# Second score piece moved from the TensorE transposes to the DMA transpose, with the pipeline schedule, adjacency loads and output chain re-timed

A Trainium2 kernel in raw Bass, reviewed for correctness before it was run.

## The reference

~~~python
import numpy as np
import jax
import jax.numpy as jnp
def _softmax(x, axis=-1):
    return jax.nn.softmax(x, axis=axis)
def _gelu(x):
    return jax.nn.gelu(x, approximate=True)
def _silu(x):
    return jax.nn.silu(x)
def _sigmoid(x):
    return jax.nn.sigmoid(x)
def _layernorm(x, axis=-1, eps=1e-05):
    m = jnp.mean(x, axis=axis, keepdims=True)
    v = jnp.var(x, axis=axis, keepdims=True)
    return (x - m) / jnp.sqrt(v + eps)
def _scatter_add(tgt, idx, src, axis=0):
    return tgt.at[idx].add(src)
def _segment_sum(src, seg, n):
    return jax.ops.segment_sum(src, seg, n)
kernel_name = 'mk_adj_resnorm_d1_adj_r2_4f5836'
def setup_inputs(seed: int=0):
    np.random.seed(seed)
    _w = jnp.asarray
    def _rec_inputs():
        import jax
        import jax.numpy as jnp
        _gk = jax.random.key(seed)
        x = -0.0005207 + 1.001 * jax.random.normal(jax.random.fold_in(_gk, 1), (4096, 128), jnp.float32)
        _a = jax.random.bernoulli(jax.random.fold_in(_gk, 2), 0.000976562, (4096, 4096))
        _a = jnp.logical_or(_a, jnp.swapaxes(_a, -1, -2))
        _a = jnp.logical_or(_a, jnp.eye(4096, dtype=bool))
        adj = _a.astype(jnp.int32)
        return (x, adj)
    x, adj = _rec_inputs()
    def _L0_gnn_setup():
        import math
        import jax, jax.numpy as jnp
        import numpy as np
        N = 4096
        F_IN = 128
        F_OUT = 128
        key = jax.random.key(seed)
        ks = jax.random.split(key, 9)
        s = 1.0 / math.sqrt(F_IN)
        return {'x': jax.random.normal(ks[0], (N, F_IN), dtype=jnp.float32), 'adj': jax.random.randint(ks[1], (N, N), 0, 2, dtype=jnp.int32), 'Wq': jax.random.uniform(ks[2], (F_OUT, F_IN), jnp.float32, -s, s), 'bq': jax.random.uniform(ks[3], (F_OUT,), jnp.float32, -s, s), 'Wk': jax.random.uniform(ks[4], (F_OUT, F_IN), jnp.float32, -s, s), 'bk': jax.random.uniform(ks[5], (F_OUT,), jnp.float32, -s, s), 'Wv': jax.random.uniform(ks[6], (F_OUT, F_IN), jnp.float32, -s, s), 'bv': jax.random.uniform(ks[7], (F_OUT,), jnp.float32, -s, s)}
    _L0_gnn_all = _L0_gnn_setup()
    _L0_gnn_in = {k: v for k, v in _L0_gnn_all.items() if k in ('Wq', 'bq', 'Wk', 'bk', 'Wv', 'bv')}
    del _L0_gnn_all
    return {'x': x, 'adj': adj, 'L0_gnn_Wq': _L0_gnn_in['Wq'], 'L0_gnn_bq': _L0_gnn_in['bq'], 'L0_gnn_Wk': _L0_gnn_in['Wk'], 'L0_gnn_bk': _L0_gnn_in['bk'], 'L0_gnn_Wv': _L0_gnn_in['Wv'], 'L0_gnn_bv': _L0_gnn_in['bv']}
def reference(x, adj, L0_gnn_Wq, L0_gnn_bq, L0_gnn_Wk, L0_gnn_bk, L0_gnn_Wv, L0_gnn_bv):
    import jax
    import jax.numpy as jnp
    def _L0_gnn_ref(x, adj, Wq, bq, Wk, bk, Wv, bv):
        import math
        import jax, jax.numpy as jnp
        import numpy as np
        N = 4096
        F_IN = 128
        F_OUT = 128
        q = x @ Wq.T + bq
        k = x @ Wk.T + bk
        v = x @ Wv.T + bv
        d = q.shape[-1]
        scores = q @ k.T / jnp.sqrt(jnp.asarray(d, q.dtype))
        neg = jnp.asarray(-9000000000000000.0, scores.dtype)
        scores = jnp.where(adj > 0, scores, neg)
        attention = jax.nn.softmax(scores, axis=-1)
        att = attention @ v
        return jax.nn.elu(att)
    x = _layernorm(x + _L0_gnn_ref(x, adj, L0_gnn_Wq, L0_gnn_bq, L0_gnn_Wk, L0_gnn_bk, L0_gnn_Wv, L0_gnn_bv), axis=-1)
    return x
_drawn_inputs = setup_inputs
def setup_inputs(seed=0):
    import zlib
    import numpy as np
    out = dict(_drawn_inputs(seed))
    spreads = {}
    factors = {'L0_gnn_bq': 8.0, 'L0_gnn_bk': 8.0}
    for name, (base, spread) in spreads.items():
        noise = np.random.default_rng([zlib.crc32(name.encode()), seed]).standard_normal(out[name].shape)
        drawn = base * np.exp(spread * noise) if base else spread * noise
        out[name] = jnp.asarray(drawn.astype(out[name].dtype))
    for name, factor in factors.items():
        out[name] = (out[name] * factor).astype(out[name].dtype)
    return out
~~~

## The kernel before

This version passed the check below.

~~~python
import math
from contextlib import ExitStack
import concourse.bass as bass
from concourse import mybir
ALU = mybir.AluOpType
ACT = mybir.ActivationFunctionType
AX_X = mybir.AxisListType.X
F32 = mybir.dt.float32
F16 = mybir.dt.float16
I32 = mybir.dt.int32
P = 128
STEPS = 8
BANK = 512
PIECE = 2 * BANK
MASKED = -9000000000000000.0
EPS = 1e-5
LOG_P_SCALE = 15.0 * math.log(2.0)
DMA_COLS = (PIECE,)
BY_DMA = len(DMA_COLS)
FIRST_PE = sum(DMA_COLS) // BANK
PE_GROUPS = STEPS - FIRST_PE
T_AT = {2: 4, 3: 5, 4: 6, 5: 7, 6: 8, 7: 9}
PV_ORDER = (2, 3, 4, 5, 6, 0, 7, 1)
POOL_OPS = 11
HAS_ATT, HAS_Y, HAS_MEAN = 2, 5, 6
def attention_kernel(nc, x, adj, wq, bq, wk, bk, wv, bv, out):
    N, D = x.shape
    TILES = N // P
    PIECES = N // PIECE
    BLOCKS = BANK // P
    SCALE = float(D) ** -0.5
    VW = 2 * D + 2
    assert D == P and N == STEPS * BANK and TILES % 2 == 0
    with ExitStack() as ctx:
        def sb(name, shape, dt):
            return ctx.enter_context(nc.sbuf_tensor(name, shape, dt))
        def psum(name, shape):
            return ctx.enter_context(nc.psum_tensor(name, shape, F32))
        def sem(name):
            return ctx.enter_context(nc.semaphore(name))
        ps_scores = [psum(f"ps_scores{n}", [P, PIECE]) for n in range(2)]
        ps_t = [psum(f"ps_t{n}", [P, BANK]) for n in range(2)]
        ps_out = [psum(f"ps_out{n}", [P, BANK]) for n in range(2)]
        x_rows = sb("x_rows", [P, TILES, D], F32)
        x_t = sb("x_t", [P, N], F32)
        w_rows = sb("w_rows", [P, 3, D], F32)
        w_t = sb("w_t", [P, 3, D], F32)
        b_cols = sb("b_cols", [P, 2], F32)
        bv_rows = sb("bv_rows", [P, D], F32)
        ident = sb("ident", [P, P], F32)
        q_hi = sb("q_hi", [P, N], F16)
        q_lo = sb("q_lo", [P, N], F16)
        k_hi = sb("k_hi", [P, N], F16)
        k_lo = sb("k_lo", [P, N], F16)
        v_parts = sb("v_parts", [P, TILES, VW], F16)
        v_sb = sb("v_sb", [P, 2, BLOCKS, D], F32)
        adj_sb = [sb(f"adj{n}", [P, N], I32) for n in range(2)]
        mask_sb = [a[:, :].bitcast(F32) for a in adj_sb]
        s_sb = [sb(f"scores{n}", [P, N], F32) for n in range(2)]
        max_parts = sb("max_parts", [P, 2, PIECES], F32)
        neg_max = sb("neg_max", [P, 2], F32)
        p_hi = sb("p_hi", [P, PE_GROUPS, BANK], F16)
        p_lo = sb("p_lo", [P, PE_GROUPS, BANK], F16)
        p_rows = [sb(f"p_rows{c}", [P, 2 * DMA_COLS[c]], F16) for c in range(BY_DMA)]
        p_turned = [[sb(f"p_turned{c}_{n}", [P, 2 * DMA_COLS[c] // P, P], F16) for n in range(2)] for c in range(BY_DMA)]
        max_raw = sb("max_raw", [P, 2], F32)
        recip = sb("recip", [P, 2], F32)
        att2 = sb("att2", [P, 2, 2 * D], F32)
        att_sum = sb("att_sum", [P, 2, D], F32)
        att = sb("att", [P, 2, D], F32)
        neg = sb("neg", [P, 2, D], F32)
        pos = sb("pos", [P, 2, D], F32)
        exp_neg = sb("exp_neg", [P, 2, D], F32)
        res = sb("res", [P, 2, D], F32)
        y = sb("y", [P, 2, D], F32)
        act_junk = sb("act_junk", [P, D], F32)
        y_sum = sb("y_sum", [P, 2], F32)
        neg_mean = sb("neg_mean", [P, 2], F32)
        sq_sum = sb("sq_sum", [P, 2], F32)
        var = sb("var", [P, 2], F32)
        rstd = sb("rstd", [P, 2], F32)
        stat_consts = sb("stat_consts", [P, 5], F32)
        expm1 = sb("expm1", [P, 2, D], F32)
        var_eps = sb("var_eps", [P, 2], F32)
        centred = sb("centred", [P, 2, D], F32)
        y_out = sb("y_out", [P, 2, D], F32)
        w_in = sem("w_in")
        b_in = sem("b_in")
        bv_in = sem("bv_in")
        x_in = [sem(f"x_in{n}") for n in range(4)]
        consts_set = sem("consts_set")
        ident_set = sem("ident_set")
        wt_ready = sem("wt_ready")
        wt_copied = sem("wt_copied")
        xt_ready = sem("xt_ready")
        xt_copied = sem("xt_copied")
        proj_ready = sem("proj_ready")
        proj_hi = sem("proj_hi")
        proj_lo = sem("proj_lo")
        v_ready = sem("v_ready")
        v_copied = sem("v_copied")
        v_lo = sem("v_lo")
        adj_in = [[sem(f"adj_in{n}_{c}") for c in range(PIECES)] for n in range(2)]
        mask_ready = sem("mask_ready")
        scores_ready = sem("scores_ready")
        masked_ready = sem("masked_ready")
        max_found = sem("max_found")
        max_ready = sem("max_ready")
        exp_done = sem("exp_done")
        pt_ready = sem("pt_ready")
        phi_ready = sem("phi_ready")
        plo_ready = sem("plo_ready")
        masking_begun = sem("masking_begun")
        turn_begun = sem("turn_begun")
        rows_hi = sem("rows_hi")
        rows_lo = sem("rows_lo")
        turned = [sem(f"turned{c}") for c in range(BY_DMA)]
        pv_done = sem("pv_done")
        recip_ready = sem("recip_ready")
        att_ready = sem("att_ready")
        relu_ready = sem("relu_ready")
        expneg_ready = sem("expneg_ready")
        ysum_ready = sem("ysum_ready")
        sqsum_ready = sem("sqsum_ready")
        pool_done = sem("pool_done")
        stored = [sem(f"stored{n}") for n in range(2)]
        x_tiled = x.rearrange("(t p) d -> p t d", p=P)
        adj_tiled = adj.rearrange("(t p) m -> t p m", p=P)
        out_tiled = out.rearrange("(t p) d -> t p d", p=P)
        XQ = TILES // 4
        def ps_xt(g):
            return ps_scores[g // 2 % 2][:, g % 2 * BANK:(g % 2 + 1) * BANK]
        ps_proj = ps_t + ps_out
        proj = [("q", 0, 3)] + [("k", g, g % 4) for g in range(STEPS)]
        AHEAD = len(proj)
        proj += [("q", g, g % 2) for g in range(1, STEPS)]
        def q_at(t):
            return [AHEAD + t - 4] if 0 <= t - 4 < STEPS - 1 else []
        def v_at(t):
            return [t - 1] if 0 <= t - 1 < STEPS else []
        def user_before(n):
            return max([m + 1 for m in range(n) if proj[m][2] == proj[n][2]], default=0)
        def last_user(bank):
            return 1 + max(n for n, p in enumerate(proj) if p[2] == bank)
        def ps_v(g):
            return ps_out[g % 2]
        def pv_count(i, g):
            return STEPS * i + PV_ORDER.index(g) + 1
        def exp_count(i, c):
            return PIECES * i + c + 1
        def bank_of(s, g):
            return (PE_GROUPS * s + g - FIRST_PE) % 2
        block = ctx.enter_context(nc.Block())
        @block.sync
        def _(sp):
            for n in range(4):
                if n == 1:
                    sp.dma_start(w_rows[:, 1, :], wk).then_inc(w_in, 16)
                    sp.dma_start(w_rows[:, 0, :], wq).then_inc(w_in, 16)
                    sp.dma_start(w_rows[:, 2, :], wv).then_inc(w_in, 16)
                sp.dma_start(x_rows[:, n * XQ:(n + 1) * XQ, :], x_tiled[:, n * XQ:(n + 1) * XQ, :]).then_inc(x_in[n], 16)
            def load_piece(i, slot, c, first):
                if not first:
                    sp.wait_ge(masked_ready, PIECES * (i - 2) + c + 1)
                cols = slice(c * PIECE, (c + 1) * PIECE)
                sp.dma_start(adj_sb[slot][:, cols], adj_tiled[i, :, cols]).then_inc(adj_in[slot][c], 16)
            def load(i, slot):
                for c in range(PIECES):
                    load_piece(i, slot, c, True)
            def store(i, slot):
                sp.wait_ge(pool_done, POOL_OPS * (i + 1))
                sp.dma_start(out_tiled[i], y_out[:, slot, :]).then_inc(stored[slot], 16)
            def turn(i, s, c):
                sp.wait_ge(rows_lo, BY_DMA * i + c + 1)
                sp.sem_inc(turn_begun, 1)
                sp.dma_start_transpose(p_turned[c][s][:, :, :], p_rows[c][:, :]).then_inc(turned[c], 16)
            def period(p, n, head=True, turns=True, stores=True, loads=True):
                if head:
                    load_piece(p + 1, 1 - n, 3, False)
                if stores:
                    store(p - 4, n)
                if loads:
                    load_piece(p + 2, n, 0, False)
                if loads:
                    load_piece(p + 2, n, 1, False)
                if turns:
                    turn(p - 1, 1 - n, 0)
                if loads:
                    load_piece(p + 2, n, 2, False)
            load(0, 0)
            load(1, 1)
            period(0, 0, head=False, turns=False, stores=False)
            period(1, 1, stores=False)
            period(2, 0, stores=False)
            period(3, 1, stores=False)
            with sp.Fori(2, TILES // 2 - 1) as pair:
                for n in range(2):
                    period(2 * pair + n, n)
            period(TILES - 2, 0, loads=False)
            period(TILES - 1, 1, head=False, loads=False)
            period(TILES, 0, head=False, loads=False)
            period(TILES + 1, 1, head=False, turns=False, loads=False)
            for i in range(TILES - 2, TILES):
                store(i, i % 2)
            for n in range(2):
                sp.wait_ge(stored[n], 16 * (TILES // 2))
        @block.gpsimd
        def _(pool):
            nc.gpsimd.memset(ident[:, :], 0.0).then_inc(consts_set, 1)
            for n, value in enumerate((-1.0 / D, 1.0 / D, EPS, -0.5, -1.0)):
                nc.gpsimd.memset(stat_consts[:, n:n + 1], value).then_inc(consts_set, 1)
            nc.gpsimd.memset(v_parts[:, :, 2 * D:VW], 1.0).then_inc(consts_set, 1)
            pool.wait_ge(consts_set, 7)
            nc.gpsimd.affine_select(out=ident[:, :], in_=ident[:, :], compare_op=ALU.not_equal, fill=1.0,
                                    base=0, pattern=[[-1, P]], channel_multiplier=1).then_inc(ident_set, 1)
            for g in range(STEPS):
                rows = slice(g * BLOCKS, (g + 1) * BLOCKS)
                pool.wait_ge(v_copied, 2 * g + 2)
                nc.gpsimd.tensor_tensor(v_parts[:, rows, 0:D], v_sb[:, g % 2], v_parts[:, rows, D:2 * D],
                                        ALU.subtract).then_inc(v_lo, 1)
            def low_rows(i, s, c):
                pool.wait_ge(rows_hi, BY_DMA * i + c + 1)
                w = DMA_COLS[c]
                nc.gpsimd.tensor_tensor(p_rows[c][:, w:], s_sb[s][:, c * PIECE:c * PIECE + w], p_rows[c][:, 0:w],
                                        ALU.subtract).then_inc(rows_lo, 1)
            def finish_y(i, s, first):
                base = POOL_OPS * i
                if not first:
                    pool.wait_ge(stored[s], 8 * (i - s))
                pool.wait_ge(att_ready, i + 1)
                nc.gpsimd.tensor_tensor(att_sum[:, s, :], att2[:, s, 0:D], att2[:, s, D:2 * D], ALU.add).then_inc(pool_done, 1)
                pool.wait_ge(pool_done, base + 1)
                nc.gpsimd.tensor_tensor(att[:, s, :], att_sum[:, s, :], bv_rows[:, :], ALU.add).then_inc(pool_done, 1)
                pool.wait_ge(relu_ready, 2 * i + 1)
                nc.gpsimd.tensor_tensor(res[:, s, :], pos[:, s, :], x_rows[:, bass.ds(i, 1), :], ALU.add).then_inc(pool_done, 1)
                pool.wait_ge(expneg_ready, i + 1)
                nc.gpsimd.tensor_tensor(expm1[:, s, :], exp_neg[:, s, :], stat_consts[:, 4:5].to_broadcast([P, D]),
                                        ALU.add).then_inc(pool_done, 1)
                pool.wait_ge(pool_done, base + 4)
                nc.gpsimd.tensor_tensor(y[:, s, :], res[:, s, :], expm1[:, s, :], ALU.add).then_inc(pool_done, 1)
            def finish_norm(i, s):
                one = slice(s, s + 1)
                base = POOL_OPS * i
                pool.wait_ge(ysum_ready, i + 1)
                nc.gpsimd.tensor_tensor(neg_mean[:, one], y_sum[:, one], stat_consts[:, 0:1], ALU.mult).then_inc(pool_done, 1)
                pool.wait_ge(pool_done, base + 6)
                nc.gpsimd.tensor_tensor(centred[:, s, :], y[:, s, :], neg_mean[:, one].to_broadcast([P, D]),
                                        ALU.add).then_inc(pool_done, 1)
                pool.wait_ge(sqsum_ready, i + 1)
                nc.gpsimd.tensor_tensor(var[:, one], sq_sum[:, one], stat_consts[:, 1:2], ALU.mult).then_inc(pool_done, 1)
                pool.wait_ge(pool_done, base + 8)
                nc.gpsimd.tensor_tensor(var_eps[:, one], var[:, one], stat_consts[:, 2:3], ALU.add).then_inc(pool_done, 1)
                pool.wait_ge(pool_done, base + 9)
                nc.gpsimd.tensor_tensor(rstd[:, one], var_eps[:, one], stat_consts[:, 3:4], ALU.pow).then_inc(pool_done, 1)
                pool.wait_ge(pool_done, base + 10)
                nc.gpsimd.tensor_tensor(y_out[:, s, :], centred[:, s, :], rstd[:, one].to_broadcast([P, D]),
                                        ALU.mult).then_inc(pool_done, 1)
            def period(p, n, has_rows=True, has_end=True, first=False):
                if has_end:
                    finish_y(p - 3, 1 - n, first)
                if has_rows:
                    low_rows(p - 1, 1 - n, 0)
                if has_end:
                    finish_norm(p - 3, 1 - n)
            period(1, 1, has_end=False)
            period(2, 0, has_end=False)
            pool.wait_ge(bv_in, 16)
            period(3, 1, first=True)
            period(4, 0, first=True)
            period(5, 1)
            with pool.Fori(3, TILES // 2) as pair:
                for n in range(2):
                    period(2 * pair + n, n)
            period(TILES, 0)
            period(TILES + 1, 1, has_rows=False)
            period(TILES + 2, 0, has_rows=False)
        @block.scalar
        def _(act):
            act.dma_start(b_cols[:, 0:1], bq.rearrange("(p a) -> p a", a=1)).then_inc(b_in, 16)
            act.dma_start(b_cols[:, 1:2], bk.rearrange("(p a) -> p a", a=1)).then_inc(b_in, 16)
            act.dma_start(bv_rows[:, :], bv.rearrange("(a d) -> a d", a=1).to_broadcast([P, D])).then_inc(bv_in, 16)
            def copy_x(g):
                act.wait_ge(xt_ready, g + 1)
                nc.scalar.activation(x_t[:, g * BANK:(g + 1) * BANK], ps_xt(g), ACT.Copy).then_inc(xt_copied, 1)
            def high_of_projection(n):
                which, g, bank = proj[n]
                cols = slice(g * BANK, (g + 1) * BANK)
                act.wait_ge(proj_ready, n + 1)
                if which == "k":
                    ins = nc.scalar.activation(k_hi[:, cols], ps_proj[bank][:, :], ACT.Identity, bias=b_cols[:, 1:2])
                else:
                    ins = nc.scalar.activation(q_hi[:, cols], ps_proj[bank][:, :], ACT.Identity, bias=b_cols[:, 0:1])
                ins.then_inc(proj_hi, 1)
            def copy_v(g):
                act.wait_ge(v_ready, g + 1)
                if g >= 2:
                    act.wait_ge(v_lo, g - 1)
                v = ps_v(g)[:, :].rearrange("p (b d) -> p b d", d=D)
                nc.scalar.activation(v_sb[:, g % 2], v, ACT.Copy).then_inc(v_copied, 1)
                nc.scalar.activation(v_parts[:, g * BLOCKS:(g + 1) * BLOCKS, D:2 * D], v, ACT.Copy).then_inc(v_copied, 1)
            copy_x(0)
            copy_x(1)
            act.wait_ge(wt_ready, 1)
            nc.scalar.activation(w_t[:, :, :], ps_t[0][:, 0:3 * D].rearrange("p (n d) -> p n d", d=D), ACT.Copy).then_inc(wt_copied, 1)
            act.wait_ge(b_in, 16 * 2)
            for g in range(2, STEPS + 2):
                if g < STEPS:
                    copy_x(g)
                if g == 2:
                    high_of_projection(0)
                high_of_projection(g - 1)
            def exp_piece(i, s, c):
                if c == 0:
                    act.wait_ge(max_ready, i + 1)
                cols = slice(c * PIECE, (c + 1) * PIECE)
                nc.scalar.activation(s_sb[s][:, cols], s_sb[s][:, cols], ACT.Exp,
                                     bias=neg_max[:, s:s + 1]).then_inc(exp_done, 1)
            def high_part(i, s, g, first):
                k = g - FIRST_PE
                act.wait_ge(pt_ready, PE_GROUPS * i + k + 1)
                if not first:
                    act.wait_ge(pv_done, pv_count(i - 1, g))
                nc.scalar.activation(p_hi[:, k, :], ps_t[bank_of(s, g)][:, :], ACT.Copy).then_inc(phi_ready, 1)
            def high_rows(i, s, c, first):
                w = DMA_COLS[c]
                act.wait_ge(exp_done, exp_count(i, c))
                if not first:
                    act.wait_ge(turned[c], 16 * i)
                nc.scalar.activation(p_rows[c][:, 0:w], s_sb[s][:, c * PIECE:c * PIECE + w], ACT.Copy).then_inc(rows_hi, 1)
            def attention(i, s):
                act.wait_ge(recip_ready, i + 1)
                nc.scalar.activation(att2[:, s, :], ps_out[s][:, 0:2 * D], ACT.Copy, scale=recip[:, s:s + 1]).then_inc(att_ready, 1)
            def elu_exp(i, s):
                act.wait_ge(pool_done, POOL_OPS * i + HAS_ATT)
                nc.scalar.activation(pos[:, s, :], att[:, s, :], ACT.Relu).then_inc(relu_ready, 1)
                nc.scalar.activation(neg[:, s, :], att[:, s, :], ACT.Relu, scale=-1.0).then_inc(relu_ready, 1)
                act.wait_ge(relu_ready, 2 * i + 2)
                nc.scalar.activation(exp_neg[:, s, :], neg[:, s, :], ACT.Exp, scale=-1.0).then_inc(expneg_ready, 1)
            def row_sum(i, s):
                act.wait_ge(pool_done, POOL_OPS * i + HAS_Y)
                nc.scalar.activation(act_junk[:, :], y[:, s, :], ACT.Copy, accum_out=y_sum[:, s:s + 1]).then_inc(ysum_ready, 1)
            def square_sum(i, s):
                act.wait_ge(pool_done, POOL_OPS * i + HAS_MEAN)
                nc.scalar.activation(act_junk[:, :], y[:, s, :], ACT.Square, bias=neg_mean[:, s:s + 1],
                                     accum_out=sq_sum[:, s:s + 1]).then_inc(sqsum_ready, 1)
            def period(p, n, has_1=True, has_2=True, has_3=True, warm=True):
                for j in range(STEPS):
                    if not warm:
                        for g in v_at(STEPS * p + j):
                            copy_v(g)
                        for m in q_at(STEPS * p + j):
                            high_of_projection(m)
                    if j == 0 and has_3:
                        attention(p - 3, 1 - n)
                    for g in range(FIRST_PE, STEPS):
                        if T_AT[g] + 1 == j + STEPS and has_2:
                            high_part(p - 2, n, g, not warm and p == 2)
                        if T_AT[g] + 1 == j and has_1:
                            high_part(p - 1, 1 - n, g, not warm and p == 1)
                    if j == 2 and has_1:
                        high_rows(p - 1, 1 - n, 0, not warm and p == 1)
                    if j % 2 == 1 and has_1:
                        exp_piece(p - 1, 1 - n, j // 2)
                    if j == 2 and has_3:
                        elu_exp(p - 3, 1 - n)
                    if j == 4 and has_3:
                        row_sum(p - 3, 1 - n)
                    if j == 6 and has_3:
                        square_sum(p - 3, 1 - n)
            period(0, 0, has_1=False, has_2=False, has_3=False, warm=False)
            period(1, 1, has_2=False, has_3=False, warm=False)
            period(2, 0, has_3=False, warm=False)
            period(3, 1)
            with act.Fori(2, TILES // 2) as pair:
                for n in range(2):
                    period(2 * pair + n, n)
            period(TILES, 0)
            period(TILES + 1, 1, has_1=False)
            period(TILES + 2, 0, has_1=False, has_2=False)
        @block.vector
        def _(dve):
            def low_of_projection(n):
                which, g, bank = proj[n]
                cols = slice(g * BANK, (g + 1) * BANK)
                dve.wait_ge(proj_hi, n + 1)
                if which == "k":
                    ins = nc.vector.scalar_tensor_tensor(out=k_lo[:, cols], in0=ps_proj[bank][:, :], scalar=b_cols[:, 1:2],
                                                         in1=k_hi[:, cols], op0=ALU.add, op1=ALU.subtract)
                else:
                    ins = nc.vector.scalar_tensor_tensor(out=q_lo[:, cols], in0=ps_proj[bank][:, :], scalar=b_cols[:, 0:1],
                                                         in1=q_hi[:, cols], op0=ALU.add, op1=ALU.subtract)
                ins.then_inc(proj_lo, 1)
            def mask_piece(i, s, c):
                cols = slice(c * PIECE, (c + 1) * PIECE)
                dve.wait_ge(adj_in[s][c], 8 * (i - s) + 16)
                nc.vector.tensor_scalar(mask_sb[s][:, cols], adj_sb[s][:, cols], 0.0, MASKED / SCALE,
                                        ALU.is_le, ALU.mult).then_inc(mask_ready, 1)
            def masked_piece(i, s, c, first):
                cols = slice(c * PIECE, (c + 1) * PIECE)
                if not first:
                    if c < BY_DMA:
                        dve.wait_ge(rows_lo, BY_DMA * (i - 2) + c + 1)
                    if 2 * c + 1 >= FIRST_PE:
                        dve.wait_ge(pt_ready, PE_GROUPS * (i - 2) + 2 * c + 2 - FIRST_PE)
                dve.wait_ge(mask_ready, PIECES * i + c + 1)
                dve.wait_ge(scores_ready, PIECES * i + c + 1)
                dve.sem_inc(masking_begun, 1)
                nc.vector.tensor_tensor_reduce(out=s_sb[s][:, cols], in0=ps_scores[c % 2][:, :], in1=mask_sb[s][:, cols],
                                               scale=SCALE, scalar=-3.0e38, op0=ALU.add, op1=ALU.max,
                                               accum_out=max_parts[:, s, c:c + 1]).then_inc(masked_ready, 1)
            def row_max(i, s):
                dve.wait_ge(masked_ready, PIECES * (i + 1))
                nc.vector.tensor_reduce(max_raw[:, s:s + 1], max_parts[:, s, :], AX_X, ALU.max,
                                        negate=True).then_inc(max_found, 1)
                dve.wait_ge(max_found, i + 1)
                nc.vector.tensor_scalar(neg_max[:, s:s + 1], max_raw[:, s:s + 1], LOG_P_SCALE, None,
                                        ALU.add).then_inc(max_ready, 1)
            def low_part(i, s, g):
                k = g - FIRST_PE
                dve.wait_ge(phi_ready, PE_GROUPS * i + k + 1)
                nc.vector.tensor_tensor(p_lo[:, k, :], ps_t[bank_of(s, g)][:, :], p_hi[:, k, :],
                                        ALU.subtract).then_inc(plo_ready, 1)
            def reciprocal(i, s):
                dve.wait_ge(pv_done, STEPS * (i + 1))
                nc.vector.reciprocal(recip[:, s:s + 1], ps_out[s][:, 2 * D:2 * D + 1]).then_inc(recip_ready, 1)
            def period(p, n, has_scores=True, has_1=True, has_2=True, warm=True, makes_mask=True):
                for j in range(STEPS):
                    if not warm:
                        for m in q_at(STEPS * p + j):
                            low_of_projection(m)
                    for g in range(FIRST_PE, STEPS):
                        if T_AT[g] + 1 == j + STEPS and has_2:
                            low_part(p - 2, n, g)
                        if T_AT[g] + 1 == j and has_1:
                            low_part(p - 1, 1 - n, g)
                    if j == 7 and has_2:
                        reciprocal(p - 2, n)
                    if j % 2 == 1 and has_scores:
                        masked_piece(p, n, j // 2, not warm and p < 2)
                        if makes_mask:
                            mask_piece(p + 1, 1 - n, j // 2)
                    if j == 7 and has_scores:
                        row_max(p, n)
            for n in range(AHEAD):
                low_of_projection(n)
                if n >= AHEAD - PIECES:
                    mask_piece(0, 0, n - AHEAD + PIECES)
            period(0, 0, has_1=False, has_2=False, warm=False)
            period(1, 1, has_2=False, warm=False)
            with dve.Fori(1, TILES // 2 - 1) as pair:
                for n in range(2):
                    period(2 * pair + n, n)
            period(TILES - 2, 0)
            period(TILES - 1, 1, makes_mask=False)
            period(TILES, 0, has_scores=False)
            period(TILES + 1, 1, has_scores=False, has_1=False)
        @block.tensor
        def _(pe):
            def project(n):
                which, g, bank = proj[n]
                if user_before(n):
                    pe.wait_ge(proj_lo, user_before(n))
                nc.tensor.matmul(ps_proj[bank][:, :], w_t[:, "qk".index(which), :], x_t[:, g * BANK:(g + 1) * BANK],
                                 start=True, stop=True).then_inc(proj_ready, 1)
            def project_v(g):
                if g < 2:
                    pe.wait_ge(proj_lo, last_user(2 + g))
                else:
                    pe.wait_ge(v_copied, 2 * g - 2)
                for b in range(BLOCKS):
                    t = g * BLOCKS + b
                    last = nc.tensor.matmul(ps_v(g)[:, b * D:(b + 1) * D], x_t[:, t * P:(t + 1) * P], w_t[:, 2, :],
                                            start=True, stop=True)
                last.then_inc(v_ready, 1)
            def transpose_x(g):
                if g % 2 == 0:
                    pe.wait_ge(x_in[g // 2], 16)
                if g >= 4:
                    pe.wait_ge(xt_copied, g - 3)
                for b in range(BLOCKS):
                    last = nc.tensor.transpose(ps_xt(g)[:, b * P:(b + 1) * P], x_rows[:, g * BLOCKS + b, :], ident[:, :])
                last.then_inc(xt_ready, 1)
            pe.wait_ge(ident_set, 1)
            transpose_x(0)
            transpose_x(1)
            pe.wait_ge(w_in, 16 * 3)
            for n in range(3):
                last = nc.tensor.transpose(ps_t[0][:, n * D:(n + 1) * D], w_rows[:, n, :], ident[:, :])
            last.then_inc(wt_ready, 1)
            for g in range(2, STEPS + 2):
                if g < STEPS:
                    transpose_x(g)
                if g == 2:
                    pe.wait_ge(wt_copied, 1)
                    pe.wait_ge(xt_copied, 1)
                    project(0)
                pe.wait_ge(xt_copied, g - 1)
                project(g - 1)
            def scores(i, j, first):
                c = j // 2
                place = ps_scores[c % 2][:, j % 2 * BANK:(j % 2 + 1) * BANK]
                cols = slice(j * BANK, (j + 1) * BANK)
                rows = bass.ds(i * P, P)
                if j % 2 == 0 and not (first and c < 2):
                    pe.wait_ge(masked_ready, PIECES * i + c - 1)
                if first:
                    pe.wait_ge(proj_lo, j + 2)
                nc.tensor.matmul(place, q_hi[:, rows], k_hi[:, cols], start=True, stop=False)
                nc.tensor.matmul(place, q_hi[:, rows], k_lo[:, cols], start=False, stop=False)
                last = nc.tensor.matmul(place, q_lo[:, rows], k_hi[:, cols], start=False, stop=True)
                if j % 2 == 1:
                    last.then_inc(scores_ready, 1)
            def transposes(i, s, g, first):
                k = g - FIRST_PE
                bank = bank_of(s, g)
                pe.wait_ge(exp_done, exp_count(i, g // 2))
                if first and k < 2:
                    pe.wait_ge(proj_lo, last_user(bank))
                else:
                    pe.wait_ge(plo_ready, PE_GROUPS * i + k - 1)
                for b in range(BLOCKS):
                    kb = g * BLOCKS + b
                    last = nc.tensor.transpose(ps_t[bank][:, b * P:(b + 1) * P], s_sb[s][:, kb * P:(kb + 1) * P], ident[:, :])
                last.then_inc(pt_ready, 1)
            def values(i, s, g, first):
                if g >= FIRST_PE:
                    pe.wait_ge(plo_ready, PE_GROUPS * i + g - FIRST_PE + 1)
                elif g % 2 == 0 or pv_count(0, g - 1) > pv_count(0, g):
                    pe.wait_ge(turned[g // 2], 16 * i + 16)
                if g == PV_ORDER[0] and not first:
                    pe.wait_ge(att_ready, i - 1)
                if first:
                    pe.wait_ge(v_copied, 2 * STEPS)
                    pe.wait_ge(v_lo, STEPS)
                for b in range(BLOCKS):
                    k = g * BLOCKS + b
                    if g >= FIRST_PE:
                        high = p_hi[:, g - FIRST_PE, b * P:(b + 1) * P]
                        low = p_lo[:, g - FIRST_PE, b * P:(b + 1) * P]
                    else:
                        high = p_turned[g // 2][s][:, g % 2 * BLOCKS + b, :]
                        low = p_turned[g // 2][s][:, DMA_COLS[g // 2] // P + g % 2 * BLOCKS + b, :]
                    nc.tensor.matmul(ps_out[s][:, 0:2 * D + 1], high, v_parts[:, k, 0:2 * D + 1],
                                     start=(g == PV_ORDER[0] and b == 0), stop=False)
                    last = nc.tensor.matmul(ps_out[s][:, D:2 * D + 1], low, v_parts[:, k, D:2 * D + 1],
                                            start=False, stop=(g == PV_ORDER[-1] and b == BLOCKS - 1))
                last.then_inc(pv_done, 1)
            def period(p, n, has_scores=True, has_1=True, has_2=True, warm=True):
                for j in range(STEPS):
                    if has_scores:
                        scores(p, j, not warm and p == 0)
                    if not warm:
                        for g in v_at(STEPS * p + j):
                            project_v(g)
                        for m in q_at(STEPS * p + j):
                            project(m)
                    for g in range(FIRST_PE, STEPS):
                        if T_AT[g] == j + STEPS and has_2:
                            transposes(p - 2, n, g, False)
                        if T_AT[g] == j and has_1:
                            transposes(p - 1, 1 - n, g, not warm)
                    if j < 7 and has_2:
                        values(p - 2, n, PV_ORDER[j + 1], False)
                    if j == 7 and has_1:
                        values(p - 1, 1 - n, PV_ORDER[0], not warm)
            period(0, 0, has_1=False, has_2=False, warm=False)
            period(1, 1, has_2=False, warm=False)
            pe.wait_ge(proj_lo, len(proj))
            pe.wait_ge(v_lo, STEPS)
            period(2, 0)
            period(3, 1)
            with pe.Fori(2, TILES // 2) as pair:
                for n in range(2):
                    period(2 * pair + n, n)
            period(TILES, 0, has_scores=False)
            period(TILES + 1, 1, has_scores=False, has_1=False)
_INS = ["x", "adj", "L0_gnn_Wq", "L0_gnn_bq", "L0_gnn_Wk", "L0_gnn_bk", "L0_gnn_Wv", "L0_gnn_bv"]
def kernel(**inputs):
    import numpy as _np
    import concourse.bacc as _bacc
    from concourse.bass_utils import run_bass_kernel_spmd as _run
    nc = _bacc.Bacc("TRN2", target_bir_lowering=False, num_devices=1)
    arrays, args = {}, []
    for name in _INS:
        a = _np.ascontiguousarray(inputs[name])
        arrays[f"in_{name}_dram"] = a
        args.append(nc.dram_tensor(f"in_{name}_dram", a.shape, mybir.dt.from_np(a.dtype), kind="ExternalInput").ap())
    out = nc.dram_tensor("out_0_dram", inputs["x"].shape, F32, kind="ExternalOutput").ap()
    attention_kernel(nc, *args, out)
    r = _run(nc, [arrays], core_ids=[0])
    return r.results[0]["out_0_dram"]
~~~

## The change

The kernel is masked attention with ELU, residual and layer norm over 32 row tiles, software-pipelined across five engines with hand-placed semaphores. This version sends two of the four 1024-column probability pieces through the DMA transpose, so TensorE transposes only groups 4 to 7. Adjacency now arrives in two halves per tile instead of four pieces, and the mask for piece 3 is built one period later. The value products of a tile fill one whole period in a new order, and the Pool and ScalarE tail work is spread around the two low-part subtractions.

~~~diff
--- before.py
+++ after.py
@@ -14,14 +14,14 @@
 PIECE = 2 * BANK
 MASKED = -9000000000000000.0
 EPS = 1e-5
 LOG_P_SCALE = 15.0 * math.log(2.0)
-DMA_COLS = (PIECE,)
+DMA_COLS = (PIECE, PIECE)
 BY_DMA = len(DMA_COLS)
 FIRST_PE = sum(DMA_COLS) // BANK
 PE_GROUPS = STEPS - FIRST_PE
-T_AT = {2: 4, 3: 5, 4: 6, 5: 7, 6: 8, 7: 9}
-PV_ORDER = (2, 3, 4, 5, 6, 0, 7, 1)
+T_AT = {4: 6, 5: 7, 6: 8, 7: 10}
+PV_ORDER = (4, 5, 6, 0, 1, 7, 2, 3)
 POOL_OPS = 11
 HAS_ATT, HAS_Y, HAS_MEAN = 2, 5, 6
 def attention_kernel(nc, x, adj, wq, bq, wk, bk, wv, bv, out):
     N, D = x.shape
@@ -99,9 +99,9 @@
         proj_lo = sem("proj_lo")
         v_ready = sem("v_ready")
         v_copied = sem("v_copied")
         v_lo = sem("v_lo")
-        adj_in = [[sem(f"adj_in{n}_{c}") for c in range(PIECES)] for n in range(2)]
+        adj_in = [[sem(f"adj_in{n}_{h}") for h in range(2)] for n in range(2)]
         mask_ready = sem("mask_ready")
         scores_ready = sem("scores_ready")
         masked_ready = sem("masked_ready")
         max_found = sem("max_found")
@@ -158,49 +158,47 @@
                     sp.dma_start(w_rows[:, 1, :], wk).then_inc(w_in, 16)
                     sp.dma_start(w_rows[:, 0, :], wq).then_inc(w_in, 16)
                     sp.dma_start(w_rows[:, 2, :], wv).then_inc(w_in, 16)
                 sp.dma_start(x_rows[:, n * XQ:(n + 1) * XQ, :], x_tiled[:, n * XQ:(n + 1) * XQ, :]).then_inc(x_in[n], 16)
-            def load_piece(i, slot, c, first):
+            def load_half(i, slot, h, first):
                 if not first:
-                    sp.wait_ge(masked_ready, PIECES * (i - 2) + c + 1)
-                cols = slice(c * PIECE, (c + 1) * PIECE)
-                sp.dma_start(adj_sb[slot][:, cols], adj_tiled[i, :, cols]).then_inc(adj_in[slot][c], 16)
+                    sp.wait_ge(masked_ready, PIECES * (i - 2) + 2 * h + 2)
+                cols = slice(2 * h * PIECE, 2 * (h + 1) * PIECE)
+                sp.dma_start(adj_sb[slot][:, cols], adj_tiled[i, :, cols]).then_inc(adj_in[slot][h], 16)
             def load(i, slot):
-                for c in range(PIECES):
-                    load_piece(i, slot, c, True)
+                for h in range(2):
+                    load_half(i, slot, h, True)
             def store(i, slot):
                 sp.wait_ge(pool_done, POOL_OPS * (i + 1))
                 sp.dma_start(out_tiled[i], y_out[:, slot, :]).then_inc(stored[slot], 16)
             def turn(i, s, c):
                 sp.wait_ge(rows_lo, BY_DMA * i + c + 1)
                 sp.sem_inc(turn_begun, 1)
                 sp.dma_start_transpose(p_turned[c][s][:, :, :], p_rows[c][:, :]).then_inc(turned[c], 16)
-            def period(p, n, head=True, turns=True, stores=True, loads=True):
+            def period(p, n, head=True, turns_0=True, turns_1=True, stores=True, loads=True):
+                if turns_1:
+                    turn(p - 2, n, 1)
                 if head:
-                    load_piece(p + 1, 1 - n, 3, False)
+                    load_half(p + 1, 1 - n, 1, False)
                 if stores:
                     store(p - 4, n)
-                if loads:
-                    load_piece(p + 2, n, 0, False)
-                if loads:
-                    load_piece(p + 2, n, 1, False)
-                if turns:
+                if turns_0:
                     turn(p - 1, 1 - n, 0)
                 if loads:
-                    load_piece(p + 2, n, 2, False)
+                    load_half(p + 2, n, 0, False)
             load(0, 0)
             load(1, 1)
-            period(0, 0, head=False, turns=False, stores=False)
-            period(1, 1, stores=False)
+            period(0, 0, head=False, turns_0=False, turns_1=False, stores=False)
+            period(1, 1, turns_1=False, stores=False)
             period(2, 0, stores=False)
             period(3, 1, stores=False)
             with sp.Fori(2, TILES // 2 - 1) as pair:
                 for n in range(2):
                     period(2 * pair + n, n)
             period(TILES - 2, 0, loads=False)
             period(TILES - 1, 1, head=False, loads=False)
             period(TILES, 0, head=False, loads=False)
-            period(TILES + 1, 1, head=False, turns=False, loads=False)
+            period(TILES + 1, 1, head=False, turns_0=False, loads=False)
             for i in range(TILES - 2, TILES):
                 store(i, i % 2)
             for n in range(2):
                 sp.wait_ge(stored[n], 16 * (TILES // 2))
@@ -222,47 +220,56 @@
                 pool.wait_ge(rows_hi, BY_DMA * i + c + 1)
                 w = DMA_COLS[c]
                 nc.gpsimd.tensor_tensor(p_rows[c][:, w:], s_sb[s][:, c * PIECE:c * PIECE + w], p_rows[c][:, 0:w],
                                         ALU.subtract).then_inc(rows_lo, 1)
-            def finish_y(i, s, first):
-                base = POOL_OPS * i
-                if not first:
-                    pool.wait_ge(stored[s], 8 * (i - s))
+            def finish_att(i, s):
                 pool.wait_ge(att_ready, i + 1)
                 nc.gpsimd.tensor_tensor(att_sum[:, s, :], att2[:, s, 0:D], att2[:, s, D:2 * D], ALU.add).then_inc(pool_done, 1)
-                pool.wait_ge(pool_done, base + 1)
+                pool.wait_ge(pool_done, POOL_OPS * i + 1)
                 nc.gpsimd.tensor_tensor(att[:, s, :], att_sum[:, s, :], bv_rows[:, :], ALU.add).then_inc(pool_done, 1)
+            def finish_y(i, s):
+                base = POOL_OPS * i
                 pool.wait_ge(relu_ready, 2 * i + 1)
                 nc.gpsimd.tensor_tensor(res[:, s, :], pos[:, s, :], x_rows[:, bass.ds(i, 1), :], ALU.add).then_inc(pool_done, 1)
                 pool.wait_ge(expneg_ready, i + 1)
                 nc.gpsimd.tensor_tensor(expm1[:, s, :], exp_neg[:, s, :], stat_consts[:, 4:5].to_broadcast([P, D]),
                                         ALU.add).then_inc(pool_done, 1)
                 pool.wait_ge(pool_done, base + 4)
                 nc.gpsimd.tensor_tensor(y[:, s, :], res[:, s, :], expm1[:, s, :], ALU.add).then_inc(pool_done, 1)
-            def finish_norm(i, s):
+            def finish_mean(i, s):
                 one = slice(s, s + 1)
                 base = POOL_OPS * i
                 pool.wait_ge(ysum_ready, i + 1)
                 nc.gpsimd.tensor_tensor(neg_mean[:, one], y_sum[:, one], stat_consts[:, 0:1], ALU.mult).then_inc(pool_done, 1)
                 pool.wait_ge(pool_done, base + 6)
                 nc.gpsimd.tensor_tensor(centred[:, s, :], y[:, s, :], neg_mean[:, one].to_broadcast([P, D]),
                                         ALU.add).then_inc(pool_done, 1)
+            def finish_norm(i, s, first):
+                one = slice(s, s + 1)
+                base = POOL_OPS * i
                 pool.wait_ge(sqsum_ready, i + 1)
                 nc.gpsimd.tensor_tensor(var[:, one], sq_sum[:, one], stat_consts[:, 1:2], ALU.mult).then_inc(pool_done, 1)
                 pool.wait_ge(pool_done, base + 8)
                 nc.gpsimd.tensor_tensor(var_eps[:, one], var[:, one], stat_consts[:, 2:3], ALU.add).then_inc(pool_done, 1)
                 pool.wait_ge(pool_done, base + 9)
                 nc.gpsimd.tensor_tensor(rstd[:, one], var_eps[:, one], stat_consts[:, 3:4], ALU.pow).then_inc(pool_done, 1)
                 pool.wait_ge(pool_done, base + 10)
+                if not first:
+                    pool.wait_ge(stored[s], 8 * (i - s))
                 nc.gpsimd.tensor_tensor(y_out[:, s, :], centred[:, s, :], rstd[:, one].to_broadcast([P, D]),
                                         ALU.mult).then_inc(pool_done, 1)
             def period(p, n, has_rows=True, has_end=True, first=False):
                 if has_end:
-                    finish_y(p - 3, 1 - n, first)
+                    finish_att(p - 3, 1 - n)
                 if has_rows:
                     low_rows(p - 1, 1 - n, 0)
                 if has_end:
-                    finish_norm(p - 3, 1 - n)
+                    finish_y(p - 3, 1 - n)
+                    finish_mean(p - 3, 1 - n)
+                if has_rows:
+                    low_rows(p - 1, 1 - n, 1)
+                if has_end:
+                    finish_norm(p - 3, 1 - n, first)
             period(1, 1, has_end=False)
             period(2, 0, has_end=False)
             pool.wait_ge(bv_in, 16)
             period(3, 1, first=True)
@@ -349,24 +356,26 @@
                         for g in v_at(STEPS * p + j):
                             copy_v(g)
                         for m in q_at(STEPS * p + j):
                             high_of_projection(m)
-                    if j == 0 and has_3:
-                        attention(p - 3, 1 - n)
                     for g in range(FIRST_PE, STEPS):
                         if T_AT[g] + 1 == j + STEPS and has_2:
                             high_part(p - 2, n, g, not warm and p == 2)
                         if T_AT[g] + 1 == j and has_1:
                             high_part(p - 1, 1 - n, g, not warm and p == 1)
                     if j == 2 and has_1:
                         high_rows(p - 1, 1 - n, 0, not warm and p == 1)
+                    if j == 6 and has_1:
+                        high_rows(p - 1, 1 - n, 1, not warm and p == 1)
                     if j % 2 == 1 and has_1:
                         exp_piece(p - 1, 1 - n, j // 2)
-                    if j == 2 and has_3:
+                    if j == 1 and has_3:
+                        attention(p - 3, 1 - n)
+                    if j == 3 and has_3:
                         elu_exp(p - 3, 1 - n)
-                    if j == 4 and has_3:
+                    if j == 5 and has_3:
                         row_sum(p - 3, 1 - n)
-                    if j == 6 and has_3:
+                    if j == 7 and has_3:
                         square_sum(p - 3, 1 - n)
             period(0, 0, has_1=False, has_2=False, has_3=False, warm=False)
             period(1, 1, has_2=False, has_3=False, warm=False)
             period(2, 0, has_3=False, warm=False)
@@ -391,9 +400,9 @@
                                                          in1=q_hi[:, cols], op0=ALU.add, op1=ALU.subtract)
                 ins.then_inc(proj_lo, 1)
             def mask_piece(i, s, c):
                 cols = slice(c * PIECE, (c + 1) * PIECE)
-                dve.wait_ge(adj_in[s][c], 8 * (i - s) + 16)
+                dve.wait_ge(adj_in[s][c // 2], 8 * (i - s) + 16)
                 nc.vector.tensor_scalar(mask_sb[s][:, cols], adj_sb[s][:, cols], 0.0, MASKED / SCALE,
                                         ALU.is_le, ALU.mult).then_inc(mask_ready, 1)
             def masked_piece(i, s, c, first):
                 cols = slice(c * PIECE, (c + 1) * PIECE)
@@ -432,20 +441,22 @@
                         if T_AT[g] + 1 == j + STEPS and has_2:
                             low_part(p - 2, n, g)
                         if T_AT[g] + 1 == j and has_1:
                             low_part(p - 1, 1 - n, g)
+                    if j % 2 == 1 and has_scores:
+                        masked_piece(p, n, j // 2, not warm and p < 2)
+                    if j == 7 and has_scores:
+                        row_max(p, n)
                     if j == 7 and has_2:
                         reciprocal(p - 2, n)
-                    if j % 2 == 1 and has_scores:
-                        masked_piece(p, n, j // 2, not warm and p < 2)
-                        if makes_mask:
-                            mask_piece(p + 1, 1 - n, j // 2)
-                    if j == 7 and has_scores:
-                        row_max(p, n)
+                    if j == 1 and has_scores:
+                        mask_piece(p, n, 3)
+                    if j in (3, 5, 7) and has_scores and makes_mask:
+                        mask_piece(p + 1, 1 - n, j // 2 - 1)
             for n in range(AHEAD):
                 low_of_projection(n)
-                if n >= AHEAD - PIECES:
-                    mask_piece(0, 0, n - AHEAD + PIECES)
+                if n > AHEAD - PIECES:
+                    mask_piece(0, 0, n - AHEAD + PIECES - 1)
             period(0, 0, has_1=False, has_2=False, warm=False)
             period(1, 1, has_2=False, warm=False)
             with dve.Fori(1, TILES // 2 - 1) as pair:
                 for n in range(2):
@@ -544,9 +555,9 @@
                                      start=(g == PV_ORDER[0] and b == 0), stop=False)
                     last = nc.tensor.matmul(ps_out[s][:, D:2 * D + 1], low, v_parts[:, k, D:2 * D + 1],
                                             start=False, stop=(g == PV_ORDER[-1] and b == BLOCKS - 1))
                 last.then_inc(pv_done, 1)
-            def period(p, n, has_scores=True, has_1=True, has_2=True, warm=True):
+            def period(p, n, has_scores=True, has_1=True, has_2=True, warm=True, first=False):
                 for j in range(STEPS):
                     if has_scores:
                         scores(p, j, not warm and p == 0)
                     if not warm:
@@ -558,17 +569,15 @@
                         if T_AT[g] == j + STEPS and has_2:
                             transposes(p - 2, n, g, False)
                         if T_AT[g] == j and has_1:
                             transposes(p - 1, 1 - n, g, not warm)
-                    if j < 7 and has_2:
-                        values(p - 2, n, PV_ORDER[j + 1], False)
-                    if j == 7 and has_1:
-                        values(p - 1, 1 - n, PV_ORDER[0], not warm)
+                    if has_2:
+                        values(p - 2, n, PV_ORDER[j], first)
             period(0, 0, has_1=False, has_2=False, warm=False)
             period(1, 1, has_2=False, warm=False)
             pe.wait_ge(proj_lo, len(proj))
             pe.wait_ge(v_lo, STEPS)
-            period(2, 0)
+            period(2, 0, first=True)
             period(3, 1)
             with pe.Fori(2, TILES // 2) as pair:
                 for n in range(2):
                     period(2 * pair + n, n)
~~~

## The check

The check is the build for the chip, then a run in the instruction-level simulator with its race detector on. The run must end, and the outputs must be finite and agree with the reference within bounds. The ways it can end:

A. it passes
B. a data race: two accesses to the same memory (SBUF, PSUM or DRAM) that nothing orders, a PSUM bank conflict among them
C. a semaphore race: a wait that different increments can meet, or an increment or clear that is not ordered with a wait and can change what the wait sees
D. deadlock or hang: instructions wait on each other for ever, whether the build finds the cycle, the simulator stops, or the run times out
E. NaN or inf turns up in an output or on the way
F. wrong values: finite, but they differ from the reference by more than the check allows
G. a read of memory that was never written or still holds another tile's data, or an access out of bounds
H. the build refuses the kernel: no space, an operand or instruction that the hardware rules do not allow, or a check of the builder such as low-precision accumulation
I. the chip stops the program with an error

## The review, before the run

Notation: in period p the scores are for tile p, exp is for p-1, values for p-2 and the output chain for p-3.

**p_turned[c][s] (riskiest).** `turn(i, s, c)` overwrites what `values(i-2)` read. Group 3 of tile i-2 now runs at j=7 of period i, after `scores(i, 7)`, so the scores chain no longer covers it. What covers it is ScalarE order. `attention(i-2)` sits at j=1 of period i+1 and waits for `recip_ready`. The reciprocal waits for `pv_done` at 8(i-1), which means all eight groups. `high_rows(i, 0)` at j=2 and `high_rows(i, 1)` at j=6 follow it. Then rows_hi, rows_lo and the SP wait `BY_DMA * i + c + 1` complete the order. Tiles 0 and 1 have no predecessor, and tile 2 is protected by `attention(0)` in period 3.

**p_rows[c].** It is rewritten only after `act.wait_ge(turned[c], 16 * i)`. Each `turned[c]` therefore has one DMA in flight, and no wait can be met by mixed increments. Two transposes (c=1 of p-2, c=0 of p-1) may overlap, but both come from SP. The Trainium skill's DMA page counts that as one stream.

**s_sb.** `masked_piece(p, c)` waits for rows_lo 2(p-2)+c+1 when c is 0 or 1. It waits for pt_ready 4(p-2)+2 when c=2 and 4(p-2)+4 when c=3. These are the last readers of each piece.

**ps_t banks.** `bank_of` gives k%2 because PE_GROUPS is 4. `plo_ready` 4i+k-1 is the low part of the previous user. In the cold start, banks 0 and 1 wait for proj_lo 15 and 16.

**p_hi and p_lo.** `pv_count(i-1, g)` matches the new PV_ORDER, whose index equals j.

**ps_out.** Group 4 waits for `att_ready` i-1, which is tile i-2 read out. Tile 0 runs with first=True and waits for v_copied 16 and v_lo 8.

**turned waits on TensorE.** Groups 0 and 2 wait. Groups 1 and 3 come later in PV_ORDER, so they inherit the wait.

**Adjacency.** `load_half` waits for masked_ready 4(i-2)+2h+2, both pieces of the half. `mask_piece` waits for 8(i-s)+16 on `c // 2`. mask_ready runs 0,1,2 in period p-1 and 3 at j=1 of period p; the prologue n=6,7,8 makes pieces 0,1,2. The order is monotone. Half 0 covers tiles 2..31 from SP periods 0..29, and half 1 from periods 1..30.

**Counters.** Pool makes 2+3+2+4 = 11 increments, so HAS_ATT, HAS_Y and HAS_MEAN still name operations 2, 5 and 6. The `stored` wait moved down but still precedes y_out, the only buffer it guards. phi_ready and plo_ready run (p-2: 5,6,7), then (p-1: 4). rows_lo ends at 64, each turned[c] at 512 and pv_done at 256.

**Deadlock.**
- SP starts period p with `turn(p-2, n, 1)`, which needs Pool period p-1, ScalarE j=6.
- TensorE needs that turn at j=6 of period p, and ScalarE needs it for `high_rows(p-1, 1)`.
- `low_rows(p-1, 1)` follows `finish_mean(p-3)`, fed by row_sum at j=5; square_sum comes at j=7.
- DVE's mask for p+1 piece 2 needs the head load, which precedes the store on SP.
- Every edge points back in time.
- The tail closes: turn(31,·,1) is in SP period 33, V(31) in TensorE period 33 and attention(31) in ScalarE period 34.

**Space.** The tensors sum to about 201,500 bytes per partition, 8 KiB more than before. The Trainium skill's SBUF page gives about 208 KiB (212,992) usable, so they fit with about 11 KB to spare.

**Layout and numerics.** Piece c=1 holds columns 1024..2047, groups 2 and 3. Its high part is at blocks 0..7 and its low part at 8..15, matching `DMA_COLS[g // 2] // P`. The split into fp16 high and low parts is unchanged.

**Least trust.** The reuse of p_turned[1], which rests on attention preceding high_rows in ScalarE's program order.

Chances: A 87%, B 4%, C 2%, D 3%, E 0.5%, F 1%, G 0.5%, H 1.5%, I 0.5%.

Forecast: A.

## The result

The version passed the check. It also gave the right result on a Trainium2 chip.

## An earlier try

An earlier version of this change deadlocked:

~~~text
DeadlockException: Deadlock detected!
simulate(): machine quiescent with 35 timeline(s) still parked — deadlock:
  core 0 I-1280: parked on SemWait { wait: SyncWait { sync_type: semaphore, id: 121, ant_name: Some("adj_in1_0"), wait_mode: sem_ge_imm, wait_value: Some(272), wait_reg: None }, receive_overhead_ns: 7 }
  core 0 I-1282: parked on DeviceAcquire { device: Engine { engine: DVE, component: WAIT_STAGE }, role: OTHER, parts: DeviceParts { mask: 65535, mode: 0 } }
  core 0 I-1284: parked on DeviceAcquire { device: Engine { engine: DVE, component: WAIT_STAGE }, role: OTHER, parts: DeviceParts { mask: 65535, mode: 0 } }
  core 0 I-1286: parked on DeviceAcquire { device: Engine { engine: DVE, component: WAIT_STAGE }, role: OTHER, parts: DeviceParts { mask: 65535, mode: 0 } }
  core 0 I-1288: parked on DeviceAcquire { device: Engine { engine: DVE, component: WAIT_STAGE }, role: OTHER, parts: DeviceParts { mask: 65535, mode: 0 } }
  core 0 I-1290: parked on DeviceAcquire { device: Engine { engine: DVE, component: WAIT_STAGE }, role: OTHER, parts: DeviceParts { mask: 65535, mode: 0 } }
[cut]
~~~

From that version to this one:

~~~diff
--- before.py
+++ after.py
@@ -450,7 +450,7 @@
                         reciprocal(p - 2, n)
                     if j == 1 and has_scores:
                         mask_piece(p, n, 3)
-                    if j in (3, 5, 7) and makes_mask:
+                    if j in (3, 5, 7) and has_scores and makes_mask:
                         mask_piece(p + 1, 1 - n, j // 2 - 1)
             for n in range(AHEAD):
                 low_of_projection(n)
~~~

## Which parts matter

Each of these was run through the same check:

- the change without its part at lines 18 to 103 (from `DMA_COLS = (PIECE,)`) of the kernel before: was refused by the build ("IndexError: list index out of range /   line 154, in attention_kernel: @block.sync /   line 192, in _: period(2, 0, stores=False)")
- the change without its part at lines 162 to 202 (from `def load_piece(i, slot, c, first):`) of the kernel before: was refused by the build ("IndexError: list index out of range /   line 154, in attention_kernel: @block.sync /   line 190, in _: load(0, 0)")

## Why

The simulator run with its race detector ended with correct outputs, and the chip gave the right result. One guard is decided by a run. The other places below rest on the code plus that pass.

**Mask trips in the drain (decided by the earlier try).** The kernel before kept the mask call inside `if j % 2 == 1 and has_scores:`. The change moves it into a condition of its own, which must carry that guard itself.

The earlier try had `if j in (3, 5, 7) and makes_mask:`. The Vector drain calls `period(TILES, 0, has_scores=False)`, where `makes_mask` stays True. At j=3 that runs `mask_piece(33, 1, 0)`. Its wait `8 * (i - s) + 16` is 8·32+16 = 272 on `adj_in[1][0]`, which matches the report: `adj_in1_0`, value 272.

The only increments come from `load_half` into slot 1, half 0. Tiles 1 to 31, odd only, make 16 loads, so the semaphore stops at 256. SP's last such load is in its period 29 (tile 31), before the Vector engine's period 32. No holder exists and this is no cycle: the increment is never issued. Adding `has_scores` removes the trip.

**Mask of piece 3.** It is now made at j=1 of its own period under `has_scores` alone. `period(TILES - 1, 1, makes_mask=False)` therefore still makes piece 3 of tile 31, the 128th `mask_ready`. Tying it to `makes_mask` would leave `masked_piece` waiting for 128 with 127 given (not run).

**Adjacency halves.** One DMA now overwrites two pieces, so SP waits for `PIECES * (i - 2) + 2 * h + 2`, the second piece of the half. With `+ 1` the load could overwrite a mask not yet read (not run). The next load follows both readers, so each `adj_in` semaphore has one DMA in flight.

**p_turned.** `turn(i, s, c)` overwrites what the products of tile i-2 read.
- All values now run in one period, j=0 to 7, so group 3 comes after `scores(i, 7)`.
- ScalarE puts `attention(i-2)` at j=1 of period i+1, before `high_rows` at j=2 and j=6. It waits on the reciprocal, which waits for `pv_done` at 8(i-1).
- Pool gives a second order. `finish_att(i-2)` waits for `att_ready` before either `low_rows(i, ·)`, and SP waits for `rows_lo`.
- Both of these rest on `attention` waiting for the reciprocal. Moving only `attention` behind `high_rows`, or only `finish_att` behind `low_rows`, would leave the other standing (not run).
- ScalarE also runs `high_part(i-1, 6)` at j=1 of period i+1, before `high_rows`. It waits for a transpose that TensorE issues after group 3 of tile i-2.

**p_rows and s_sb.** `act.wait_ge(turned[c], 16 * i)` precedes each rewrite of `p_rows[c]`. `masked_piece` waits for `rows_lo` on pieces 0 and 1, and for `pt_ready` 4(i-2)+2 and 4(i-2)+4 on pieces 2 and 3.

**Pool split.** The operations remain 2+3+2+4 = 11, so `HAS_ATT`, `HAS_Y` and `HAS_MEAN` still name operations 2, 5 and 6. `finish_mean` stands before the second `low_rows`, which waits for ScalarE's j=6. The `stored` wait still precedes the only write of `y_out`.

**Parts left out.** Both runs were refused with IndexError while the SP block was being built. Without the constants, SP's `period(2, 0, ...)` asks for transpose piece 1, which does not exist. Without the SP part, `load` indexes past the two `adj_in` semaphores of a slot. These show that the parts must go together, and nothing about ordering.

**Not settled.** No run removes one wait at a time, so which of the doubled orders matters is read from the code. No timings are shown, so whether the schedule is faster is open.

## On a chip

A simulator pass leaves open how real DMA timing behaves when `turn(p-2, n, 1)` and `turn(p-1, 1-n, 0)` are in flight together. Both are issued from SP, and the Trainium skill's DMA page ("DMA: Bandwidth & Descriptors") describes the silent corruption between different transposing streams, counting the transposes issued from SP as one. The chip run shown gave the right result, but how many runs it covered is not shown.

## The review in hindsight

The forecast was right. The steps that carried it were the order on `p_turned` after the values moved to one period, the second-piece wait in `load_half`, and the count of 11 Pool operations.

Two flaws are real.

"What covers it is ScalarE order" names one of several orders. Pool's `finish_att(p - 3, 1 - n)` at the head of each period from 3 on waits for `att_ready` before both `low_rows` calls, so the place of least trust was held more than once.

"The tail closes" checks the last turn, values and attention, but not the Vector drain. There `period(TILES, 0, has_scores=False)` leaves `makes_mask` True, and only `has_scores` in the new mask condition keeps off a wait for 272 on a semaphore that ends at 256. That is exactly where the earlier try hung. The review did give the order of the mask pieces and the load ranges (tiles up to 31). Setting those ranges against the drain calls would have closed the point.

## What to carry to other kernels

When a call is lifted out of a guarded block, list the guards it loses and run the new condition through every prologue and drain call with the flags it passes and the defaults it leaves. For each wait in the drain, compute its target and compare it with the total of all increments: here 272 was asked of a semaphore that ends at 256. A hang of this kind has no cycle, so looking only for engines that wait on each other does not find it.
